# A change to a kernel

A Trainium2 kernel in Tile for eight cores. Each change is traced through the code before it is run; then its result is given, and at the end why.

## The inputs

From the reference program:

~~~python
kernel_name = 'mk_xattn_ffn_d1_seqx_r8_c1fb85'
~~~

The reference program's inputs, by name, type and shape, before any split over the cores:

~~~text
x: bfloat16 [32, 64, 128]
ctx_768: bfloat16 [32, 64, 96]
L0_xattn_Wq: bfloat16 [128, 128]
L0_xattn_Wk: bfloat16 [128, 96]
L0_xattn_Wv: bfloat16 [128, 96]
L0_xattn_Wo: bfloat16 [128, 128]
L0_ffn_Wr: bfloat16 [128, 8]
L0_ffn_W1: bfloat16 [8, 128, 512]
L0_ffn_b1: bfloat16 [8, 512]
L0_ffn_W2: bfloat16 [8, 512, 128]
L0_ffn_b2: bfloat16 [8, 128]
~~~

## The kernel

This version passes the check below.

~~~python
import numpy as np
import ml_dtypes
import concourse.bass as bass
from concourse import mybir
BF = mybir.dt.bfloat16
F16 = mybir.dt.float16
F32 = mybir.dt.float32
I32 = mybir.dt.int32
ALU = mybir.AluOpType
ACTF = mybir.ActivationFunctionType
AX = mybir.AxisListType
ET = mybir.EngineType
ROWS = ("core_a", "core_b", "hbm")
E, F, D, H, DK, CAP = 8, 512, 128, 16, 8, 64
SLOTS = E * CAP
STEP = 128
SCALE = float(DK) ** -0.5
SAFE = 1e25
def input_shard_spec():
    return {"x": (ROWS, None, None), "ctx_768": (ROWS, None, None)}
def _consts():
    upper = np.triu(np.ones((128, 128)), 1)
    base = np.tile(np.arange(8) * STEP, (128, 1))
    expand = np.zeros((128, SLOTS))
    for e in range(E):
        expand[e::32, e * CAP : (e + 1) * CAP] = 1
    return np.concatenate([upper, base, expand], 1).astype(ml_dtypes.bfloat16)
def _scalars():
    p = np.arange(128)
    mask = np.stack([(p % 32 // 8 == j) for j in range(4)], 1)
    key = np.stack([STEP * (2 * ch + p // 64) + p % 64 for ch in range(4)], 1)
    e = np.arange(8)
    weight = np.tile(np.concatenate([STEP * e, STEP * (7 - e)]), (128, 1))
    misc = np.stack([p < 64, p >= 64, 64 + p % 64, STEP * p], 1)
    return np.concatenate([mask, key, weight, misc], 1).astype(np.float32)
def kernel(tc, ins, outs):
    nc = tc.nc
    x, ctx, out = ins["x"], ins["ctx_768"], outs[0]
    Wq, Wk, Wv, Wo = (ins["L0_xattn_W" + n] for n in "qkvo")
    Wr, W1, b1, W2, b2 = (ins["L0_ffn_" + n] for n in ("Wr", "W1", "b1", "W2", "b2"))
    V, A, T, G = nc.vector, nc.scalar, nc.tensor, nc.gpsimd
    cst_d = nc.inline_tensor(_consts(), name="cst")
    cf_d = nc.inline_tensor(_scalars(), name="cf")
    with (
        tc.sbuf_pool(name="sb", bufs=1) as sb,
        tc.psum_pool(name="ps", bufs=1) as ps,
        tc.manual_schedule(engines={ET.PE, ET.Activation, ET.DVE, ET.Pool}),
    ):
        def S(shape, dt=BF, name=None):
            return sb.tile(shape, dt, name=name, tag=name)
        banks = [ps.tile([128, 512], F32, name=f"bank{i}", tag=f"bank{i}") for i in range(8)]
        def P(bank, off, shape, name=None):
            n = int(np.prod(shape[1:]))
            v = banks[bank][0 : shape[0], off // 4 : off // 4 + n]
            dims = "abcd"[: len(shape) - 1]
            if len(shape) > 2:
                v = v.rearrange(f"p ({' '.join(dims)}) -> p {' '.join(dims)}", **dict(zip(dims, shape[1:])))
            return v
        def transpose(dst, src, rows=None):
            T.matmul(dst, lhsT=src, rhs=eye[:], start=True, stop=True)
        nc.scalar.preload_act_table_set("natural_log_exp_and_others")
        ct = S([128, 2, 96], BF, "ct")
        eye = S([128, 128], BF, "eye")
        G.memset(eye[:], 0.0)
        G.affine_select(out=eye[:], in_=eye[:], compare_op=ALU.not_equal, fill=1.0, base=0, pattern=[[-1, 128]],
                        channel_multiplier=1)
        xt = S([128, 2, 128], BF, "xt")
        nc.sync.dma_start(out=xt[:], in_=x[:, :, :].flatten_outer_dims().rearrange("(p t) d -> p t d", p=128))
        nc.sync.dma_start(out=ct[:], in_=ctx[:, :, :].flatten_outer_dims().rearrange("(p t) d -> p t d", p=128))
        wq, wk, wv, wo = S([128, 128], BF, "wq"), S([128, 96], BF, "wk"), S([128, 96], BF, "wv"), S([128, 128], BF, "wo")
        wr = S([128, 8], BF, "wr")
        for t, w in ((wk, Wk), (wq, Wq), (wv, Wv), (wo, Wo), (wr, Wr)):
            nc.sync.dma_start(out=t[:], in_=w[:, :])
        w1 = S([128, E, F], BF, "w1")
        nc.sync.dma_start(out=w1[:], in_=W1[:, :, :].rearrange("e d f -> d e f"))
        w2 = S([128, E, 4, D], BF, "w2")
        nc.sync.dma_start(out=w2[:], in_=W2[:, :, :].rearrange("e (p c) d -> p e c d", c=4))
        b1t = S([128, F], BF, "b1t")
        for c in range(4):
            nc.sync.dma_start(out=b1t[32 * c : 32 * c + 8, :], in_=b1[:, :])
        b2t = S([40, D], BF, "b2t")
        for c in range(2):
            nc.sync.dma_start(out=b2t[32 * c : 32 * c + 8, :], in_=b2[:, :])
        cf = S([128, 28], F32, "cf")
        G.dma_start(out=cf[:], in_=cf_d[:, :])
        cst = S([128, 128 + 8 + SLOTS], BF, "cst")
        G.dma_start(out=cst[:], in_=cst_d[:, :])
        upper, base, expand = cst[:, 0:128], cst[:, 128:136], cst[:, 136 : 136 + SLOTS]
        mask, slotid, weight, misc = cf[:, 0:4], cf[:, 4:8], cf[:, 8:24], cf[:, 24:28]
        iota = S([128, E, CAP], F16, "iota")
        G.iota(iota[:], pattern=[[STEP, E], [1, CAP]], base=0, channel_multiplier=0, allow_small_or_imprecise_dtypes=True)
        slots = S([128, 4, 256], F16, "slots")
        for k in range(2):
            G.iota(slots[64 * k : 64 * k + 64], pattern=[[2 * STEP, 4], [0, 256]], base=k * STEP, channel_multiplier=1,
                   allow_small_or_imprecise_dtypes=True)
        eye16 = S([128, 128], F16, "eye16")
        G.tensor_copy(out=eye16[:], in_=eye[:])
        eye32 = S([128, 128], F32, "eye32")
        G.tensor_copy(out=eye32[:], in_=eye[:])
        ones = S([128, 128], BF, "ones")
        V.memset(ones[:], 1.0)
        eps = S([128, 1], F32, "eps")
        V.memset(eps[:], 1e-5)
        vaug = S([128, 2, H, 2, 9], BF, "vaug")
        V.memset(vaug[:], 0.0)
        for b2_ in range(2):
            V.memset(vaug[64 * b2_ : 64 * b2_ + 64, :, :, b2_, 8:9], 1.0)
        ic = S([128, 2, 128], BF, "ic")
        V.tensor_scalar(out=ic[:, 1], in0=eye[:], scalar1=-1.0 / 128, scalar2=None, op0=ALU.add)
        V.tensor_copy(out=ic[:, 0], in_=eye[:])
        cen = ic[:, 1]
        every = S([128, 8, 2, 128], BF, "every")
        mine = S([128, 2, 128], BF, "mine")
        def warm(n, bank, cols=64, off=0):
            for _ in range(n):
                T.matmul(banks[bank][:, off : off + cols], lhsT=ones[:], rhs=ones[:, 0:cols], start=True, stop=True)
        def warm64(n, bank, cols=128, off=256):
            for _ in range(n):
                for k in range(2):
                    T.matmul(banks[bank][64 * k : 64 * k + 64, off : off + cols], lhsT=ones[:, 0:64], rhs=ones[:, 0:cols],
                             start=True, stop=True, tile_position=(0, 64 * k))
        xTp, cTp = P(0, 0, [128, 2, 128]), P(1, 0, [96, 2, 128])
        wkTp, wqTp, wvTp = P(2, 0, [96, 128]), P(3, 0, [128, 128]), P(1, 1024, [96, 128])
        xcp, kp, qp, rbc, vp = P(0, 0, [128, 2, 128]), P(4, 0, [128, 256]), P(5, 0, [128, 256]), P(6, 0, [128, 256]), P(7, 0, [128, 2, 128])
        sp = [P(g, 0, [128, 2, 4, 64]) for g in range(4)]
        xT = S([128, 2, 128], BF, "xT")
        xc = S([128, 4, 2, 32], BF, "xc")
        cT = S([96, 4, 2, 32], BF, "cT")
        wqT, wkT, wvT = S([128, 128], BF, "wqT"), S([96, 128], BF, "wkT"), S([96, 128], BF, "wvT")
        kT = S([128, 256], BF, "kT")
        km = S([128, 4, 256], BF, "km")
        qs = S([128, 256], F32, "qs")
        qT = S([128, 256], BF, "qT")
        st = S([128, 2, 6], F32, "st")
        mv = S([128, 2, 2], F32, "mv")
        rstd = S([128, 2], F32, "rstd")
        dg = S([128, 2, 128], BF, "dg")
        PT = S([128, 4, 2, 4, 64], BF, "PT")
        warm(33, 7)
        for t in range(2):
            V.bn_stats(out=st[:, t, :], in_=xt[:, t, :])
            transpose(xTp[:, t, :], xt[:, t, :])
        for t in range(2):
            V.bn_aggr(out=mv[:, t, :], in_=st[:, t, :])
        A.copy(out=xT[:], in_=xTp[:])
        warm(4, 7)
        for t in range(2):
            transpose(cTp[:, t, :], ct[:, t, :])
        A.activation(out=rstd[:], in_=mv[:, :, 1], func=ACTF.Ln, bias=eps[:])
        A.copy(out=cT[:], in_=cTp[:].rearrange("d t (b q) -> d b t q", b=4))
        warm(1, 7)
        transpose(wkTp[:], wk[:])
        T.matmul(xcp[:].rearrange("d t k -> d (t k)"), lhsT=cen, rhs=xT[:].rearrange("d t k -> d (t k)"), start=True, stop=True)
        V.tensor_copy(out=wkT[:], in_=wkTp[:])
        transpose(wqTp[:], wq[:])
        A.activation(out=rstd[:], in_=rstd[:], func=ACTF.Exp, scale=-0.5)
        A.copy(out=xc[:], in_=xcp[:].rearrange("d t (b q) -> d b t q", b=4))
        V.tensor_copy(out=wqT[:], in_=wqTp[:])
        warm(4, 7)
        T.matmul(kp[:], lhsT=wkT[:], rhs=cT[:].rearrange("d b t q -> d (b t q)"), start=True, stop=True)
        warm(2, 7)
        for t in range(2):
            V.tensor_scalar(out=dg[:, t, :], in0=eye[:], scalar1=rstd[:, t : t + 1], scalar2=None, op0=ALU.mult)
        A.copy(out=kT[:], in_=kp[:])
        T.matmul(qp[:], lhsT=wqT[:], rhs=xc[:].rearrange("d b t q -> d (b t q)"), start=True, stop=True)
        T.matmul(rbc[:], lhsT=ones[:], rhs=dg[:].rearrange("k t (b q) -> k b t q", b=4), start=True, stop=True)
        warm(2, 7)
        transpose(wvTp[:], wv[:])
        A.copy(out=qs[:], in_=qp[:])
        def mask_k(eng, j):
            if eng is A:
                A.activation(out=km[:, j, :], in_=kT[:], func=ACTF.Copy, scale=mask[:, j : j + 1])
            elif eng is G:
                G.tensor_tensor(out=km[:, j, :], in0=kT[:], in1=mask[:, j : j + 1].to_broadcast([128, 256]), op=ALU.mult)
            else:
                V.tensor_scalar(out=km[:, j, :], in0=kT[:], scalar1=mask[:, j : j + 1], scalar2=None, op0=ALU.mult)
        mask_k(G, 3)
        mask_k(V, 0)
        mask_k(V, 1)
        mask_k(A, 2)
        A.copy(out=wvT[:], in_=wvTp[:])
        V.tensor_tensor(out=qT[:], in0=rbc[:], in1=qs[:], op=ALU.mult)
        warm(9, 5)
        for j in range(4):
            for bp in range(2):
                for b2_ in range(2):
                    cs = slice(128 * bp + 64 * b2_, 128 * bp + 64 * b2_ + 64)
                    for g in range(4):
                        r = slice(32 * g, 32 * g + 32)
                        T.matmul(sp[g][64 * b2_ : 64 * b2_ + 64, bp, j], lhsT=km[r, j, cs], rhs=qT[r, cs],
                                 start=True, stop=True, tile_position=(32 * g, 64 * b2_))
        for p in range(2):
            T.matmul(vp[:, p, :], lhsT=cT[:, 2 * p : 2 * p + 2].rearrange("d b t q -> d (b t q)"), rhs=wvT[:],
                     start=True, stop=True)
        for g in range(4):
            A.activation(out=PT[:, g], in_=sp[g], func=ACTF.Exp, scale=SCALE)
        for b2_ in range(2):
            r = slice(64 * b2_, 64 * b2_ + 64)
            V.tensor_copy(out=vaug[r, :, :, b2_, 0:8], in_=vp[r].rearrange("k b (h d) -> k b h d", h=H))
        woP, rp, wop = P(6, 0, [128, 256]), P(6, 1024, [128, 8]), P(7, 0, [128, 8])
        T.matmul(woP[:], lhsT=wo[:], rhs=ic[:].rearrange("k a o -> k (a o)"), start=True, stop=True)
        T.matmul(rp, lhsT=cen, rhs=wr[:], start=True, stop=True)
        wrh = S([128, 2, 8], BF, "wrh")
        V.tensor_copy(out=wrh[:, 0, :], in_=rp)
        V.tensor_tensor(out=wrh[:, 1, :], in0=rp, in1=wrh[:, 0, :], op=ALU.subtract)
        wox = S([128, 256], BF, "wox")
        V.tensor_copy(out=wox[:], in_=woP[:])
        wowr = S([128, 8], BF, "wowr")
        po = [P(4 + i, 0, [128, 8, 2, 9]) for i in range(2)]
        oTp = [P(2 + i, 0, [128, 128]) for i in range(2)]
        o = S([128, 2, H, 8], BF, "o")
        rden = S([128, H, 2], F32, "rden")
        cum, lg = P(7, 0, [128, 2, 8]), P(0, 0, [128, 2, 8])
        x1c = [P(1, 0, [128, 128]), P(4, 0, [128, 128])]
        def acc(out, lhsT, rhs, start, stop=False, pos=None):
            kw = {} if pos is None else {"tile_position": pos}
            T.matmul(out, lhsT=lhsT, rhs=rhs, start=start, stop=stop, skip_group_check=True, **kw)
        def o_transpose(hh):
            for b2_ in range(2):
                T.matmul(oTp[b2_][64 * hh : 64 * hh + 64], lhsT=o[:, b2_, 8 * hh : 8 * hh + 8].rearrange("q h d -> q (h d)"),
                         rhs=eye[:], start=True, stop=True, tile_position=(0, 64 * hh))
        def pv(g):
            hh = g // 2
            for j in range(4):
                h = 4 * g + j
                for bp in range(2):
                    T.matmul(po[hh][64 * bp : 64 * bp + 64, h % 8].rearrange("q b d -> q (b d)"), lhsT=PT[:, g, bp, j, :],
                             rhs=vaug[:, bp, h].rearrange("k b d -> k (b d)"), start=True, stop=True,
                             tile_position=(0, 64 * bp))
        def normalise(hh):
            hs = slice(8 * hh, 8 * hh + 8)
            V.reciprocal(out=rden[:, hs], in_=po[hh][:, :, :, 8])
            V.tensor_tensor(out=o[:, :, hs].rearrange("q b h d -> q h b d"), in0=po[hh][:, :, :, 0:8],
                            in1=rden[:, hs].unsqueeze(3).to_broadcast([128, 8, 2, 8]), op=ALU.mult)
        for g in range(4):
            pv(g)
            if g < 3:
                warm64((5, 3, 5)[g], 5)
            if g == 1:
                T.matmul(wop, lhsT=wo[:], rhs=wrh[:, 0, :], start=True, stop=False)
                T.matmul(wop, lhsT=wo[:], rhs=wrh[:, 1, :], start=False, stop=True)
                V.tensor_copy(out=wowr[:], in_=wop)
            if g % 2 == 1:
                normalise(g // 2)
        o_transpose(0)
        warm64(6, 2)
        o_transpose(1)
        for t in range(2):
            acc(lg[:, t, :], xT[:, t, :], wrh[:, 0, :], t == 0)
            acc(lg[:, t, :], xT[:, t, :], wrh[:, 1, :], False)
        for t in range(2):
            acc(x1c[t], xT[:, t, :], ic[:, 1], True)
            acc(cum[:, t, :], eye[:], base, t == 0)
        bad = S([128, 34], BF, "bad")
        rok = S([128, 2, 32], F32, "rok")
        rd = rden[:].rearrange("p h b -> p (h b)")
        G.tensor_scalar(out=rok[:, 0], in0=rd, scalar1=1.0 / SAFE, scalar2=-512.0, op0=ALU.is_ge, op1=ALU.mult)
        G.tensor_scalar(out=rok[:, 1], in0=rd, scalar1=SAFE, scalar2=None, op0=ALU.is_le)
        G.tensor_tensor(out=rok[:, 0], in0=rok[:, 0], in1=rok[:, 1], op=ALU.mult)
        G.tensor_scalar(out=bad[:, 0:32], in0=rok[:, 0], scalar1=512.0, scalar2=None, op0=ALU.add)
        oT = S([128, 2, 2, 2, 32], BF, "oT")
        def o_evac():
            for b2_, cp in ((0, A.copy), (1, V.tensor_copy)):
                cp(out=oT[:, :, :, b2_, :].rearrange("i t b q -> i b t q"),
                   in_=oTp[b2_].rearrange("i (b t q) -> i b t q", b=2, t=2))
        o_evac()
        def oTt(t):
            return oT[:, t].rearrange("i b c q -> i (b c q)")
        acc(x1c[0], oTt(0), wox[:, 128:256], False, True)
        for t in range(2):
            acc(lg[:, t, :], oTt(t), wowr[:], False, True)
        acc(x1c[1], oTt(1), wox[:, 128:256], False, True)
        warm(8, 5, 128, 256)
        mx = S([128, 2], F32, "mx")
        V.tensor_reduce(out=mx[:], in_=lg[:], axis=AX.X, op=ALU.max)
        oh = S([128, 2, 8], BF, "oh")
        V.tensor_tensor(out=oh[:], in0=lg[:], in1=mx[:].unsqueeze(2).to_broadcast([128, 2, 8]), op=ALU.is_equal)
        tie = S([128, 2, 4], F32, "tie")
        cnt = P(6, 1024, [128, 8])
        for t in range(2):
            acc(cnt, ones[:], oh[:, t, :], t == 0, t == 1)
        acc(cum[:, 0, :], upper, oh[:, 0, :], False, True)
        acc(cum[:, 1, :], ones[:], oh[:, 0, :], False)
        acc(cum[:, 1, :], upper, oh[:, 1, :], False, True)
        dlt = S([128, 2, 8], F32, "dlt")
        V.tensor_tensor(out=dlt[:], in0=lg[:], in1=mx[:].unsqueeze(2).to_broadcast([128, 2, 8]), op=ALU.subtract)
        ssq = S([128, 2], F32, "ssq")
        sqs = S([128, 2, 128], BF, "sqs")
        xl = S([128, 2, 128], BF, "xl")
        key = S([128, 2], F32, "key")
        scr = S([128, 2, 8], F32, "scr")
        rstd2 = S([128, 2], F32, "rstd2")
        for t in range(2):
            A.activation(out=sqs[:, t], in_=x1c[t], func=ACTF.Square, scale=128.0 ** -0.5, accum_out=ssq[:, t : t + 1])
        A.activation(out=rstd2[:], in_=ssq[:], func=ACTF.Ln, bias=eps[:])
        A.activation(out=rstd2[:], in_=rstd2[:], func=ACTF.Exp, scale=-0.5)
        V.tensor_copy(out=xl[:, 0], in_=x1c[0])
        nc.scalar.preload_act_table_set("gelu_and_others")
        ovw = S([128, 2, 8], F32, "ovw")
        ovi = S([128, 2], I32, "ovi")
        vb = S([128, 2], F32, "vb")
        same = S([128, 1], F32, "same")
        def rank(t):
            V.scalar_tensor_tensor(out=scr[:, t], in0=cum[:, t], scalar=1.0, in1=oh[:, t], op0=ALU.mult, op1=ALU.mult,
                                   accum_out=key[:, t : t + 1])
        V.scalar_tensor_tensor(out=ovw[:], in0=cnt.unsqueeze(1).to_broadcast([128, 2, 8]), scalar=float(CAP),
                               in1=weight.rearrange("p (k e) -> p k e", k=2), op0=ALU.is_gt, op1=ALU.mult)
        rank(0)
        V.tensor_reduce(out=ovi[:], in_=ovw[:], axis=AX.X, op=ALU.max)
        rank(1)
        V.tensor_copy(out=xl[:, 1], in_=x1c[1])
        w1o, w2o = S([128, 2, F], BF, "w1o"), S([128, 2, 4, D], BF, "w2o")
        _, eid = nc.values_load_multi_w_load_instructions(ovi[0:1, 0:2], engines=[ET.SP], min_val=0, max_val=7 * STEP,
                                                          skip_runtime_bounds_check_because="a maximum of weights 0..7*STEP")
        row = [eid[0], 7 * STEP - eid[1]]
        for k in range(2):
            nc.sync.dma_start(out=w1o[:, k, :], in_=W1[:, :, :].rearrange("e d f -> (e d) f")[bass.ds(row[k], 128), :])
        for k in range(2):
            nc.sync.dma_start(out=w2o[:, k].rearrange("p c d -> p (c d)"),
                              in_=W2[:, :, :].rearrange("e (p c) d -> (e p) (c d)", c=4)[bass.ds(row[k], 128), :])
        pm = S([128, 2, SLOTS], BF, "pm")
        cut = [slice(0, 320), slice(320, 512)]
        gp = [P(4, 0, [128, 320]), P(5, 0, [128, 192])]
        xs = S([128, SLOTS], BF, "xs")
        h = S([128, 4, SLOTS], BF, "h")
        b1v = b1t[:].rearrange("e (p c) -> e c p", c=4)
        w1v = w1[:].rearrange("d e (p c) -> d e c p", c=4)
        hp = [P(c, 0, [128, SLOTS]) for c in range(4)]
        for c in range(4):
            T.matmul(hp[c], lhsT=b1v[32 * c : 32 * c + 8, c, :], rhs=expand[32 * c : 32 * c + 8, :], start=True, stop=False,
                     tile_position=(32 * c, 0))
        keyp = P(7, 1024, [128, 2, 128])
        key16 = S([128, 2], F16, "key16")
        G.tensor_copy(out=key16[:], in_=key[:])
        for t in range(2):
            acc(keyp[:, t], key16[:, t : t + 1].to_broadcast([128, 128]), eye16[:], False, True)
        yp = P(6, 0, [128, 2, 128])
        for t in range(2):
            acc(yp[:, t], xT[:, t, :], ic[:, 0], False)
            acc(yp[:, t], oTt(t), wox[:, 0:128], False)
        ind = S([8, 2], BF, "ind")
        expo = S([8, 128], BF, "expo")
        dio = S([128, 2, CAP], F16, "dio")
        pmo = S([128, 2, 2, CAP], BF, "pmo")
        keyo = S([128, 1], F32, "keyo")
        keyt = S([128, 2], F32, "keyt")
        th = S([128, 2, 8], F32, "th")
        t1 = S([128, 2, 8], F32, "t1")
        sm = S([128, 2], F32, "sm")
        keyb = S([128, 2, 128], F16, "keyb")
        for t in range(2):
            V.tensor_scalar(out=pm[:, t, :], in0=iota[:].rearrange("p e s -> p (e s)"), scalar1=key[:, t : t + 1],
                            scalar2=rstd2[:, t : t + 1], op0=ALU.is_equal, op1=ALU.mult)
            for i in range(2):
                T.matmul(gp[i], lhsT=xl[:, t, :], rhs=pm[:, t, cut[i]], start=(t == 0), stop=(t == 1))
        vd = S([128, 2], F32, "vd")
        hpo = P(7, 0, [128, 4, 128])
        V.tensor_copy(out=keyb[:], in_=keyp)
        G.tensor_copy(out=vb[:, 0:1], in_=ovi[:, 0:1])
        G.tensor_scalar(out=vb[:, 1:2], in0=ovi[:, 1:2], scalar1=-1.0, scalar2=float(7 * STEP), op0=ALU.mult, op1=ALU.add)
        G.tensor_scalar(out=ind[:], in0=vb[0:8], scalar1=misc[0:8, 3:4], scalar2=None, op0=ALU.is_equal)
        G.tensor_copy(out=expo[:].rearrange("p (k s) -> p k s", k=2), in_=ind[:].unsqueeze(2).to_broadcast([8, 2, CAP]))
        G.tensor_tensor(out=dlt[:], in0=dlt[:], in1=rstd2[:].unsqueeze(2).to_broadcast([128, 2, 8]), op=ALU.mult)
        V.scalar_tensor_tensor(out=dio[:], in0=iota[:, 0:1, :].to_broadcast([128, 2, CAP]), scalar=float(CAP),
                               in1=vb[:].unsqueeze(2).to_broadcast([128, 2, CAP]), op0=ALU.add, op1=ALU.add)
        for c in range(4):
            acc(hpo[:, c, :], b1v[0:8, c, :], expo[0:8], c == 0)
        A.copy(out=xs[:, cut[0]], in_=gp[0])
        V.tensor_copy(out=xs[:, cut[1]], in_=gp[1])
        A.activation(out=th[:], in_=dlt[:], func=ACTF.Tanh, scale=0.5)
        G.tensor_scalar(out=same[:], in0=vb[:, 0:1], scalar1=vb[:, 1:2], scalar2=4096.0, op0=ALU.is_equal, op1=ALU.mult)
        G.tensor_copy(out=vd[:, 0:1], in_=vb[:, 0:1])
        G.tensor_tensor(out=vd[:, 1:2], in0=same[:], in1=vb[:, 1:2], op=ALU.add)
        G.tensor_scalar(out=t1[:], in0=th[:], scalar1=-1.0, scalar2=1.0, op0=ALU.mult, op1=ALU.add)
        G.tensor_tensor(out=keyt[:], in0=misc[:, 0:2], in1=vd[:], op=ALU.mult)
        G.tensor_tensor(out=keyo[:], in0=keyt[:, 0:1], in1=keyt[:, 1:2], op=ALU.add)
        G.tensor_tensor(out=keyo[:], in0=keyo[:], in1=misc[:, 2:3], op=ALU.add)
        for t in range(2):
            V.tensor_scalar(out=pmo[:, t], in0=dio[:], scalar1=key[:, t : t + 1], scalar2=rstd2[:, t : t + 1],
                            op0=ALU.is_equal, op1=ALU.mult)
        def up(c):
            for e in range(E):
                T.matmul(hp[c][:, e * CAP : (e + 1) * CAP], lhsT=w1v[:, e, c, :], rhs=xs[:, e * CAP : (e + 1) * CAP],
                         start=False, stop=(e == E - 1))
            A.activation(out=h[:, c, :], in_=hp[c], func=ACTF.Gelu)
        gpo = P(6, 1536, [128, 128])
        xso = S([128, 128], BF, "xso")
        up(0)
        up(1)
        for t in range(2):
            acc(gpo, xl[:, t, :], pmo[:, t].rearrange("p k s -> p (k s)"), False, t == 1)
        up(2)
        up(3)
        V.tensor_copy(out=xso[:], in_=gpo)
        V.reciprocal(out=t1[:], in_=t1[:])
        V.tensor_reduce(out=sm[:], in_=t1[:], axis=AX.X, op=ALU.add)
        G.tensor_scalar(out=sm[:], in0=sm[:], scalar1=2.0, scalar2=-8.0, op0=ALU.mult, op1=ALU.add)
        G.tensor_tensor(out=sm[:], in0=sm[:], in1=rstd2[:], op=ALU.mult)
        psc = S([128, 2], BF, "psc")
        with nc.allow_low_precision("bf16 matmul operand"):
            V.reciprocal(out=psc[:], in_=sm[:])
        G.tensor_tensor(out=tie[:], in0=oh[:, :, 0:4], in1=oh[:, :, 4:8], op=ALU.add)
        G.tensor_tensor(out=tie[:, :, 0:2], in0=tie[:, :, 0:2], in1=tie[:, :, 2:4], op=ALU.add)
        G.tensor_tensor(out=tie[:, :, 0:1], in0=tie[:, :, 0:1], in1=tie[:, :, 1:2], op=ALU.add)
        G.tensor_scalar(out=bad[:, 32:34], in0=tie[:, :, 0], scalar1=512.0, scalar2=-512.0, op0=ALU.mult, op1=ALU.add)
        pmT = S([128, 5, 2, 128], BF, "pmT")
        V.tensor_tensor(out=pmT[:, 0:4].rearrange("p c t k -> p c (t k)"),
                        in0=keyb[:].rearrange("p t k -> p (t k)").unsqueeze(1).to_broadcast([128, 4, 256]), in1=slots[:],
                        op=ALU.is_equal)
        V.tensor_scalar(out=pmT[:, 4], in0=keyb[:], scalar1=keyo[:], scalar2=None, op0=ALU.is_equal)
        c4, s4 = S([1, 42], F32, "c4"), S([1, 1], F32, "s4")
        flag = S([1, 1], I32, "flag")
        row = P(6, 1024, [1, 42])
        op = [P(4 + i, 0, [128, 2, 128]) for i in range(2)]
        os_ = S([128, 5, 128], BF, "os_")
        for ch in (0, 2, 1, 3):
            i = 32 * (ch // 2)
            r = slice(i, i + 8)
            acc(op[ch // 2][:, ch % 2, :], expand[r, 128 * ch : 128 * ch + 128], b2t[r], ch % 2 == 0, pos=(i, 0))
        def down(c, i):
            for ch in (2 * i, 2 * i + 1):
                for k in range(2):
                    e = 2 * ch + k
                    acc(op[ch // 2][64 * k : 64 * k + 64, ch % 2, :], h[:, c, e * CAP : (e + 1) * CAP], w2[:, e, c, :],
                        False, c == 3, (0, 64 * k))
        def unsort(ch):
            for t in range(2):
                acc(yp[:, t], pmT[:, ch, t, :], os_[:, ch, :], False, ch == 4)
        opo, psp = P(1, 0, [128, 128]), P(2, 0, [128, 5])
        ho = S([128, 4, 128], BF, "ho")
        psl = S([128, 5], F32, "psl")
        def up_ov():
            for c in range(4):
                for k in range(2):
                    acc(hpo[:, c, CAP * k : CAP * k + CAP], w1o[:, k, :].rearrange("d (p c) -> d c p", c=4)[:, c, :],
                        xso[:, CAP * k : CAP * k + CAP], False, True)
            A.activation(out=ho[:], in_=hpo, func=ACTF.Gelu)
        for c in range(4):
            for k in range(2):
                acc(hpo[:, c, CAP * k : CAP * k + CAP], w1o[:, k, :].rearrange("d (p c) -> d c p", c=4)[:, c, :],
                    xso[:, CAP * k : CAP * k + CAP], False, True)
        A.activation(out=ho[:], in_=hpo, func=ACTF.Gelu)
        acc(opo, expo[0:8], b2t[0:8], True)
        for ch in range(5):
            for t in range(2):
                lhsT = pmo[:, t].rearrange("p k s -> p (k s)") if ch == 4 else pm[:, t, 128 * ch : 128 * ch + 128]
                acc(psp[:, ch : ch + 1], lhsT, psc[:, t : t + 1], ch + t == 0, t == 1)
        V.tensor_copy(out=psl[:], in_=psp)
        acc(P(6, 1056, [64, 34]), ones[:, 0:64], bad[:], False, True)
        V.tensor_scalar(out=c4[:], in0=row, scalar1=2.0 * CAP, scalar2=4.0, op0=ALU.is_gt, op1=ALU.mult)
        V.scalar_tensor_tensor(out=c4[:], in0=row, scalar=float(CAP), in1=c4[:], op0=ALU.is_gt, op1=ALU.add, accum_out=s4[:])
        V.tensor_scalar(out=flag[:], in0=s4[:], scalar1=3.0, scalar2=None, op0=ALU.is_ge)
        for i in range(2):
            for c in range(4):
                down(c, i)
            if i == 0:
                V.tensor_tensor(out=os_[:, 0:2], in0=op[0], in1=psl[:, 0:2].unsqueeze(2).to_broadcast([128, 2, 128]), op=ALU.mult)
        A.activation(out=os_[:, 2], in_=op[1][:, 0], func=ACTF.Copy, scale=psl[:, 2:3])
        V.tensor_scalar(out=os_[:, 3], in0=op[1][:, 1], scalar1=psl[:, 3:4], scalar2=None, op0=ALU.mult)
        for c in range(4):
            for k in range(2):
                acc(opo[64 * k : 64 * k + 64, :], ho[:, c, CAP * k : CAP * k + CAP], w2o[:, k, c, :], False, c == 3, (0, 64 * k))
        A.activation(out=os_[:, 4], in_=opo, func=ACTF.Copy, scale=psl[:, 4:5])
        for ch in range(5):
            unsort(ch)
        slow = nc.values_load(flag[0:1, 0:1], engines=[ET.PE, ET.Activation, ET.DVE], min_val=0, max_val=1,
                              skip_runtime_bounds_check_because="a comparison")
        A.copy(out=mine[:], in_=yp)
        with tc.If(slow, preferred_fallthrough_block=False):
            Pq = S([128, 4, 2, 4, 64], BF, "Pq")
            sS = S([128, 2, 4, 64], F32, "sS")
            smx = S([128, 2, 4], F32, "smx")
            for g in range(4):
                r = slice(32 * g, 32 * g + 32)
                for j in range(4):
                    for bp in range(2):
                        for b2_ in range(2):
                            cs = slice(128 * bp + 64 * b2_, 128 * bp + 64 * b2_ + 64)
                            T.matmul(sp[g][64 * b2_ : 64 * b2_ + 64, bp, j], lhsT=qT[r, cs], rhs=km[r, j, cs],
                                     start=True, stop=True, tile_position=(32 * g, 64 * b2_))
                V.tensor_reduce(out=smx[:], in_=sp[g], axis=AX.X, op=ALU.max)
                V.tensor_tensor(out=sS[:], in0=sp[g], in1=smx[:].unsqueeze(3).to_broadcast([128, 2, 4, 64]), op=ALU.subtract)
                A.activation(out=Pq[:, g], in_=sS[:], func=ACTF.Exp, scale=SCALE)
                for j in range(4):
                    for bp in range(2):
                        for b2_ in range(2):
                            r = slice(64 * b2_, 64 * b2_ + 64)
                            T.matmul(sp[g][r, bp, j], lhsT=Pq[r, g, bp, j], rhs=eye[r, r], start=True, stop=True,
                                     tile_position=(64 * b2_, 64 * b2_))
                V.tensor_copy(out=PT[:, g], in_=sp[g])
            for g in range(4):
                pv(g)
            for hh in range(2):
                normalise(hh)
                o_transpose(hh)
            o_evac()
            for t in range(2):
                acc(lg[:, t, :], xT[:, t, :], wrh[:, 0, :], t == 0)
                acc(lg[:, t, :], xT[:, t, :], wrh[:, 1, :], False)
                acc(lg[:, t, :], oTt(t), wowr[:], False, True)
                acc(x1c[t], xT[:, t, :], ic[:, 1], True)
                acc(x1c[t], oTt(t), wox[:, 128:256], False, True)
            V.tensor_reduce(out=mx[:], in_=lg[:], axis=AX.X, op=ALU.max)
            first = S([128, 2, 8], F32, "first")
            fmx = S([128, 2], F32, "fmx")
            mx8 = mx[:].unsqueeze(2).to_broadcast([128, 2, 8])
            V.tensor_tensor(out=first[:], in0=lg[:], in1=mx8, op=ALU.is_equal)
            V.tensor_tensor(out=dlt[:], in0=lg[:], in1=mx8, op=ALU.subtract)
            V.scalar_tensor_tensor(out=first[:], in0=weight[:, 8:16].unsqueeze(1).to_broadcast([128, 2, 8]), scalar=1.0,
                                   in1=first[:], op0=ALU.add, op1=ALU.mult)
            V.tensor_reduce(out=fmx[:], in_=first[:], axis=AX.X, op=ALU.max)
            V.tensor_tensor(out=first[:], in0=first[:], in1=fmx[:].unsqueeze(2).to_broadcast([128, 2, 8]), op=ALU.is_equal)
            for t in range(2):
                A.activation(out=sqs[:, t], in_=x1c[t], func=ACTF.Square, accum_out=ssq[:, t : t + 1])
            A.activation(out=rstd2[:], in_=ssq[:], func=ACTF.Ln, scale=1.0 / 128, bias=eps[:])
            A.activation(out=rstd2[:], in_=rstd2[:], func=ACTF.Exp, scale=-0.5)
            for t in range(2):
                V.tensor_scalar(out=xl[:, t], in0=x1c[t], scalar1=rstd2[:, t : t + 1], scalar2=None, op0=ALU.mult)
                A.activation(out=th[:, t], in_=dlt[:, t], func=ACTF.Exp, scale=rstd2[:, t : t + 1],
                             accum_out=sm[:, t : t + 1])
            V.reciprocal(out=sm[:], in_=sm[:])
            V.tensor_tensor(out=first[:], in0=first[:], in1=sm[:].unsqueeze(2).to_broadcast([128, 2, 8]), op=ALU.mult)
            xnp, x1p = P(5, 0, [128, 2, 128]), P(7, 0, [128, 2, 128])
            xnT = S([128, 2, 128], BF, "xnT")
            res = S([128, 2, 128], F32, "res")
            hs_ = S([128, 4, 256], BF, "hs_")
            for t in range(2):
                transpose(xnp[:, t, :], xl[:, t, :])
                acc(x1p[:, t, :], xT[:, t, :], ic[:, 0], t == 0)
                acc(x1p[:, t, :], oTt(t), wox[:, 0:128], False, True)
            V.tensor_copy(out=xnT[:], in_=xnp)
            V.tensor_copy(out=res[:], in_=x1p)
            for e in range(E):
                sel = expand[0:8, e * CAP : e * CAP + 1]
                for c in range(4):
                    T.matmul(hp[c][:, 0:256], lhsT=b1v[0:8, c, :], rhs=sel.to_broadcast([8, 256]), start=True, stop=False)
                    T.matmul(hp[c][:, 0:256], lhsT=w1v[:, e, c, :], rhs=xnT[:].rearrange("d t k -> d (t k)"), start=False,
                             stop=True)
                    A.activation(out=hs_[:, c], in_=hp[c][:, 0:256], func=ACTF.Gelu)
                for t in range(2):
                    T.matmul(op[t][:, 0], lhsT=sel.to_broadcast([8, 128]), rhs=b2t[0:8], start=True, stop=False)
                    for c in range(4):
                        T.matmul(op[t][:, 0], lhsT=hs_[:, c, 128 * t : 128 * t + 128], rhs=w2[:, e, c, :], start=False,
                                 stop=(c == 3))
                    V.scalar_tensor_tensor(out=res[:, t], in0=op[t][:, 0], scalar=first[:, t, e : e + 1], in1=res[:, t],
                                           op0=ALU.mult, op1=ALU.add)
            A.copy(out=mine[:], in_=res[:])
        ovw_ = out[:, :, :].flatten_outer_dims().rearrange("(r p t) d -> p r t d", r=8, p=128)
        with tc.collective(replica_groups=[list(range(8))], shared_outs=[every[:]], sems=4) as cc:
            for i in range(4):
                r = slice(32 * i, 32 * i + 32)
                cc.remote_dma_broadcast_einops(every[r], mine[r], remote_sem=cc.sems[i], repeat="R p t f -> S p R t f")
            for i in range(4):
                r = slice(32 * i, 32 * i + 32)
                cc.wait_inc(cc.sems[i], 16, acquire=[every[r]])
                (nc.sync, nc.scalar)[i % 2].dma_start(out=ovw_[r], in_=every[r])
~~~

## The check

Each version is built for the chip and then run in the instruction-level simulator with its race detector on. The run must end, and the outputs must be finite and agree with the reference within bounds. A version can fail by a data race, a semaphore race, a deadlock, NaN or inf, wrong values, a read of memory that it has not written, or a refusal by the build. The simulator fills memory that was never written with NaN and refuses most reads of bytes that still belong to an earlier tile. Tile gives a tile its slot at its first write; tiles of one tag take their slots in the order in which the code first writes them, while other ready work may be reordered; a deadlock over slots is found when the kernel is built. The race detector takes semaphore waits and drains, with what follows from them, as order. Queue order serves between TensorE's matmuls and transposes, except in the row-tile case below; on another engine it does not order a compute instruction's write after an earlier compute instruction's read, whatever the distance. It also counts as data races, when nothing orders them, two engines on one PSUM bank and 32-partition quadrant, reads included; two matmuls from different row tiles of one tiling mode into one bank and quadrant; and two Pool instructions in which different Q7 cores both read or both write the same 16 partitions, the cores being counted from each operand's start partition. A wait on an engine's compute instruction covers its earlier compute instructions. Most reads of SBUF or PSUM bytes last written under another tensor's name are refused, padding included.

## Change 1, to the kernel above

~~~diff
--- before.py
+++ after.py
@@ -251,7 +251,7 @@
         for t in range(2):
             acc(x1c[t], xT[:, t, :], ic[:, 1], True)
             acc(cum[:, t, :], eye[:], base, t == 0)
-        bad = S([128, 34], BF, "bad")
+        bad = S([128, 32], BF, "bad")
         rok = S([128, 2, 32], F32, "rok")
         rd = rden[:].rearrange("p h b -> p (h b)")
         G.tensor_scalar(out=rok[:, 0], in0=rd, scalar1=1.0 / SAFE, scalar2=-512.0, op0=ALU.is_ge, op1=ALU.mult)
@@ -275,10 +275,10 @@
         V.tensor_reduce(out=mx[:], in_=lg[:], axis=AX.X, op=ALU.max)
         oh = S([128, 2, 8], BF, "oh")
         V.tensor_tensor(out=oh[:], in0=lg[:], in1=mx[:].unsqueeze(2).to_broadcast([128, 2, 8]), op=ALU.is_equal)
-        tie = S([128, 2, 4], F32, "tie")
         cnt = P(6, 1024, [128, 8])
         for t in range(2):
             acc(cnt, ones[:], oh[:, t, :], t == 0, t == 1)
+        acc(P(6, 1056, [128, 32]), ones[:], bad[:], False, True)
         acc(cum[:, 0, :], upper, oh[:, 0, :], False, True)
         acc(cum[:, 1, :], ones[:], oh[:, 0, :], False)
         acc(cum[:, 1, :], upper, oh[:, 1, :], False, True)
@@ -373,11 +373,6 @@
         G.tensor_tensor(out=vd[:, 1:2], in0=same[:], in1=vb[:, 1:2], op=ALU.add)
         G.tensor_scalar(out=t1[:], in0=th[:], scalar1=-1.0, scalar2=1.0, op0=ALU.mult, op1=ALU.add)
         G.tensor_tensor(out=keyt[:], in0=misc[:, 0:2], in1=vd[:], op=ALU.mult)
-        G.tensor_tensor(out=keyo[:], in0=keyt[:, 0:1], in1=keyt[:, 1:2], op=ALU.add)
-        G.tensor_tensor(out=keyo[:], in0=keyo[:], in1=misc[:, 2:3], op=ALU.add)
-        for t in range(2):
-            V.tensor_scalar(out=pmo[:, t], in0=dio[:], scalar1=key[:, t : t + 1], scalar2=rstd2[:, t : t + 1],
-                            op0=ALU.is_equal, op1=ALU.mult)
         def up(c):
             for e in range(E):
                 T.matmul(hp[c][:, e * CAP : (e + 1) * CAP], lhsT=w1v[:, e, c, :], rhs=xs[:, e * CAP : (e + 1) * CAP],
@@ -391,26 +386,27 @@
             acc(gpo, xl[:, t, :], pmo[:, t].rearrange("p k s -> p (k s)"), False, t == 1)
         up(2)
         up(3)
-        V.tensor_copy(out=xso[:], in_=gpo)
         V.reciprocal(out=t1[:], in_=t1[:])
         V.tensor_reduce(out=sm[:], in_=t1[:], axis=AX.X, op=ALU.add)
-        G.tensor_scalar(out=sm[:], in0=sm[:], scalar1=2.0, scalar2=-8.0, op0=ALU.mult, op1=ALU.add)
-        G.tensor_tensor(out=sm[:], in0=sm[:], in1=rstd2[:], op=ALU.mult)
-        psc = S([128, 2], BF, "psc")
-        with nc.allow_low_precision("bf16 matmul operand"):
-            V.reciprocal(out=psc[:], in_=sm[:])
-        G.tensor_tensor(out=tie[:], in0=oh[:, :, 0:4], in1=oh[:, :, 4:8], op=ALU.add)
-        G.tensor_tensor(out=tie[:, :, 0:2], in0=tie[:, :, 0:2], in1=tie[:, :, 2:4], op=ALU.add)
-        G.tensor_tensor(out=tie[:, :, 0:1], in0=tie[:, :, 0:1], in1=tie[:, :, 1:2], op=ALU.add)
-        G.tensor_scalar(out=bad[:, 32:34], in0=tie[:, :, 0], scalar1=512.0, scalar2=-512.0, op0=ALU.mult, op1=ALU.add)
+        V.tensor_copy(out=xso[:], in_=gpo)
         pmT = S([128, 5, 2, 128], BF, "pmT")
         V.tensor_tensor(out=pmT[:, 0:4].rearrange("p c t k -> p c (t k)"),
                         in0=keyb[:].rearrange("p t k -> p (t k)").unsqueeze(1).to_broadcast([128, 4, 256]), in1=slots[:],
                         op=ALU.is_equal)
+        G.tensor_scalar(out=sm[:], in0=sm[:], scalar1=2.0, scalar2=-8.0, op0=ALU.mult, op1=ALU.add)
+        G.tensor_tensor(out=sm[:], in0=sm[:], in1=rstd2[:], op=ALU.mult)
+        G.tensor_tensor(out=keyo[:], in0=keyt[:, 0:1], in1=keyt[:, 1:2], op=ALU.add)
+        G.tensor_tensor(out=keyo[:], in0=keyo[:], in1=misc[:, 2:3], op=ALU.add)
+        for t in range(2):
+            V.tensor_scalar(out=pmo[:, t], in0=dio[:], scalar1=key[:, t : t + 1], scalar2=rstd2[:, t : t + 1],
+                            op0=ALU.is_equal, op1=ALU.mult)
+        psc = S([128, 2], BF, "psc")
+        with nc.allow_low_precision("bf16 matmul operand"):
+            V.reciprocal(out=psc[:], in_=sm[:])
         V.tensor_scalar(out=pmT[:, 4], in0=keyb[:], scalar1=keyo[:], scalar2=None, op0=ALU.is_equal)
-        c4, s4 = S([1, 42], F32, "c4"), S([1, 1], F32, "s4")
+        c4, s4 = S([1, 40], F32, "c4"), S([1, 2], F32, "s4")
         flag = S([1, 1], I32, "flag")
-        row = P(6, 1024, [1, 42])
+        row = P(6, 1024, [1, 40])
         op = [P(4 + i, 0, [128, 2, 128]) for i in range(2)]
         os_ = S([128, 5, 128], BF, "os_")
         for ch in (0, 2, 1, 3):
@@ -446,21 +442,23 @@
                 lhsT = pmo[:, t].rearrange("p k s -> p (k s)") if ch == 4 else pm[:, t, 128 * ch : 128 * ch + 128]
                 acc(psp[:, ch : ch + 1], lhsT, psc[:, t : t + 1], ch + t == 0, t == 1)
         V.tensor_copy(out=psl[:], in_=psp)
-        acc(P(6, 1056, [64, 34]), ones[:, 0:64], bad[:], False, True)
+        V.tensor_reduce(out=s4[:, 1:2], in_=cnt[0:1], axis=AX.X, op=ALU.add)
         V.tensor_scalar(out=c4[:], in0=row, scalar1=2.0 * CAP, scalar2=4.0, op0=ALU.is_gt, op1=ALU.mult)
-        V.scalar_tensor_tensor(out=c4[:], in0=row, scalar=float(CAP), in1=c4[:], op0=ALU.is_gt, op1=ALU.add, accum_out=s4[:])
-        V.tensor_scalar(out=flag[:], in0=s4[:], scalar1=3.0, scalar2=None, op0=ALU.is_ge)
+        V.scalar_tensor_tensor(out=c4[:], in0=row, scalar=float(CAP), in1=c4[:], op0=ALU.is_gt, op1=ALU.add,
+                               accum_out=s4[:, 0:1])
+        V.tensor_scalar(out=s4[:, 1:2], in0=s4[:, 1:2], scalar1=256.0, scalar2=None, op0=ALU.is_gt)
+        V.scalar_tensor_tensor(out=flag[:], in0=s4[:, 0:1], scalar=3.0, in1=s4[:, 1:2], op0=ALU.is_ge, op1=ALU.max)
         for i in range(2):
             for c in range(4):
                 down(c, i)
             if i == 0:
                 V.tensor_tensor(out=os_[:, 0:2], in0=op[0], in1=psl[:, 0:2].unsqueeze(2).to_broadcast([128, 2, 128]), op=ALU.mult)
         A.activation(out=os_[:, 2], in_=op[1][:, 0], func=ACTF.Copy, scale=psl[:, 2:3])
-        V.tensor_scalar(out=os_[:, 3], in0=op[1][:, 1], scalar1=psl[:, 3:4], scalar2=None, op0=ALU.mult)
+        A.activation(out=os_[:, 3], in_=op[1][:, 1], func=ACTF.Copy, scale=psl[:, 3:4])
         for c in range(4):
             for k in range(2):
                 acc(opo[64 * k : 64 * k + 64, :], ho[:, c, CAP * k : CAP * k + CAP], w2o[:, k, c, :], False, c == 3, (0, 64 * k))
-        A.activation(out=os_[:, 4], in_=opo, func=ACTF.Copy, scale=psl[:, 4:5])
+        V.tensor_scalar(out=os_[:, 4], in0=opo, scalar1=psl[:, 4:5], scalar2=None, op0=ALU.mult)
         for ch in range(5):
             unsort(ch)
         slow = nc.values_load(flag[0:1, 0:1], engines=[ET.PE, ET.Activation, ET.DVE], min_val=0, max_val=1,
~~~

### Trace

1. The diff, hunk by hunk.
 - Hunk 1: `bad` shrinks from [128, 34] to [128, 32] bf16.
 - Hunk 2: `tie` is dropped. A matmul of `ones` with `bad` into bank 6, byte 1056, 32 columns, is added after the `cnt` matmuls.
 - Hunk 3: the two Pool writes of `keyo` and the two DVE writes of `pmo` are removed from before `def up`.
 - Hunk 4: the `xso` copy moves below the `t1` reciprocal and `sm` reduction. The Pool `tie` work goes. The two Pool writes of `sm` and the `keyo`, `pmo` and `psc` writes now follow the first `pmT` write. `c4` and `row` become 40 wide, and `s4` becomes [1, 2].
 - Hunk 5: the late 34-column matmul goes. A DVE sum of `cnt` is added, and `flag` is built from two tests. The `os_` evacuations of columns 3 and 4 swap engines.

2. Hunks 1 and 2, the early matmul. Does `bad` have every column written first? The Pool line `G.tensor_scalar(out=bad[:, 0:32], ...)` writes all 32 columns and stands before `o_evac()`, so it precedes the new `acc(P(6, 1056, [128, 32]), ones[:], bad[:], False, True)`. Pool to PE is a tracked dependency, and Tile emits its wait.

3. Does the flagless matmul add onto stale data? Bank 6 holds 512 fp32 columns. `cnt` is at 1024/4 = 256 to 263, and the new output is at 1056/4 = 264 to 295. The first `cnt` matmul has start = (t == 0), over 128 partitions. The Trainium skill's PSUM page says such a matmul clears the bits of the whole 2 KiB bank on the quadrants written, and that a later flagless matmul overwrites where the bit is clear. The second `cnt` matmul sets only columns 256 to 263. Columns 264 to 295 are therefore clear and get overwritten. `yp` uses 0 to 255 and `gpo` uses 384 to 511, so nothing overlaps. This closes.

4. Lifetime of `cnt` and `row`. `row = P(6, 1024, [1, 40])` covers columns 256 to 295, which is exactly `cnt` plus the 32 columns. Both are written before the reads in hunk 5. The 40-wide `c4` matches.

5. Hunk 3 and hunk 4, `pmo`. Where are its readers and writers in the new text? Going down the file:
 - `pmo = S([128, 2, 2, CAP], BF, "pmo")` creates the tile, with no write.
 - Hunk 3 deletes `V.tensor_scalar(out=pmo[:, t], in0=dio[:], ...)` from its place after the `keyt` multiply.
 - `up(0)` and `up(1)` follow.
 - Then comes the loop `acc(gpo, xl[:, t, :], pmo[:, t].rearrange("p k s -> p (k s)"), False, t == 1)`. It is a context line of hunk 4, so it is unchanged and unmoved.
 - Then `up(2)`, `up(3)`, the `t1` reciprocal, the `sm` reduction, the `xso` copy from `gpo`, the `pmT[:, 0:4]` write, the Pool lines, and only then `V.tensor_scalar(out=pmo[:, t], ...)`.

6. Could the printed gap hide another write of `pmo`? Hunk 3 covers old lines 373 to 383 and hunk 4 begins at old line 391. The lines between are the body of `up`, `gpo`, `xso`, `up(0)`, `up(1)` and the loop header, all present in the full kernel. None writes `pmo`. The offset also agrees: five lines removed takes 391 to 386.

7. The two trips of the loop. At t = 0 the moving operand is `pmo[:, 0]`, 128 columns of bf16, and nothing has been written there. At t = 1 it is `pmo[:, 1]`, likewise. The block runs under `tc.manual_schedule` with PE and DVE listed. Could the scheduler move the DVE write ahead of the PE read? Dependencies are recorded in trace order: the read comes first and the write after it, so the tracked relation makes the later DVE write wait for the PE read. No producer edge leads to the matmul. The read meets a tile without a first write, hence without contents, on every schedule.

8. What would the values be otherwise? `gpo` feeds `xso`, which feeds `hpo`, `ho`, `opo` and `os_[:, 4]`, then `yp`. NaN there would reach the output, but the matmul's operand read comes first. The unwritten read is thus the earlier event.

9. `keyo`. Its Pool writes precede both `pmT[:, 4]` and any other reader, and `keyt` is written above hunk 4. Nothing is read early.

10. `psc` and `sm`. The DVE reduction writes `sm`, Pool rewrites it twice, and the DVE reciprocal reads it afterwards. `psc` is first read by the `psp` matmuls further down. The order holds.

11. Hunk 5, the flag. `V.tensor_reduce(out=s4[:, 1:2], in_=cnt[0:1], ...)` reads one PSUM input on DVE, which is legal. `s4[:, 0:1]` gets the accumulator output, and `s4[:, 1:2]` is then compared against 256. Without ties the eight counts sum to 2 × 128 = 256, so the test gives 0. The last line takes the maximum of two 0/1 values into int32. Both inputs start at partition 0. It is sound.

12. The swapped evacuations. `A.activation(out=os_[:, 3], in_=op[1][:, 1], ...)` reads bank 5, and the DVE line reads `opo` in bank 1. Both are legal PSUM readers, and each has its producers before it.

13. Weighing. The flag rework, the early `bad` matmul and the engine swap all close. The moved `pmo` writes do not: the `gpo` matmuls between `up(1)` and `up(2)` read `pmo` with no earlier write under any name, certain on every schedule. The forecast is a refused read of unwritten memory, with NaN in the output only as a downstream consequence.

Verdict before the run: it reads memory that it has not written, or goes out of bounds (chance of passing: 3 in 100).

### Result

The version read memory that it had not written, or went out of bounds.

~~~text
concourse.bass_interp.WorkerFailure: Worker process crashed during simulation: 1 (exit code 1), 2 (exit code 1), 3 (exit code 1), 4 (exit code 1), 5 (exit code 1), 6 (exit code 1), 7 (exit code 1), 8 (exit code 1)
Worker 1 raised RuntimeError: Attempt to read data for sbuf tensor pmo_524 (id: 75) accessed memory that's uninitialized
(The other workers' errors are in this exception's `raised`, and on stderr.)
~~~

## Trying a fix

Steps 5 to 7 found it: the unwritten SBUF tensor `pmo_524` is `pmo`, read by the `gpo` matmuls before its two DVE writes. Those writes must precede that loop; just above `gpo` their inputs `dio`, `key` and `rstd2` exist. The `keyo` move can stay.

~~~diff
--- before.py
+++ after.py
@@ -379,4 +379,7 @@
                          start=False, stop=(e == E - 1))
             A.activation(out=h[:, c, :], in_=hp[c], func=ACTF.Gelu)
+        for t in range(2):
+            V.tensor_scalar(out=pmo[:, t], in0=dio[:], scalar1=key[:, t : t + 1], scalar2=rstd2[:, t : t + 1],
+                            op0=ALU.is_equal, op1=ALU.mult)
         gpo = P(6, 1536, [128, 128])
         xso = S([128, 128], BF, "xso")
@@ -398,7 +401,4 @@
         G.tensor_tensor(out=keyo[:], in0=keyt[:, 0:1], in1=keyt[:, 1:2], op=ALU.add)
         G.tensor_tensor(out=keyo[:], in0=keyo[:], in1=misc[:, 2:3], op=ALU.add)
-        for t in range(2):
-            V.tensor_scalar(out=pmo[:, t], in0=dio[:], scalar1=key[:, t : t + 1], scalar2=rstd2[:, t : t + 1],
-                            op0=ALU.is_equal, op1=ALU.mult)
         psc = S([128, 2], BF, "psc")
         with nc.allow_low_precision("bf16 matmul operand"):
~~~

With both halves of `pmo` written before the `gpo` loop, the matmuls gain a producer to wait for, and the later `psp` readers are served too. No tile or space is added, and the DVE order of these writes is that of the passing kernel. What remains is a fault hidden so far: the early `bad` matmul in bank 6 or the two-part `flag`. Both were recounted and look sound, so a pass is likely. Chance of passing: 90 in 100.

The patched version passed the check.

The run confirms that the patch cures the fault in the simulator, though the patched version was not run on a chip. Both halves of `pmo` are written before the `gpo` loop reads them, with no order beyond what that read needs. The patch gives up the later place of the two `pmo` writes and keeps the later `keyo` writes. The early `bad` matmul and the new `flag` passed only together with the rest.

## Why change 1 failed

The rule is the check's own: most reads of memory the version has not written are refused, the `gpo` matmuls' read of `pmo` among them. Before the change the `pmo` loop stood above `def up`, so the `gpo` matmuls had a DVE producer to wait for.

On a chip (not run) the matmul would multiply whatever bytes lay in that SBUF, and `gpo`, `xso`, `hpo`, `ho`, `opo` and finally `yp` would take the result, so the harm is real.

The trace in hindsight. The forecast was right. Step 5 decided it; step 6 ruled out a hidden write and step 7 a reordering.

The patched version passes with hunks 1, 2 and 5 unchanged. For the check that settles the early `bad` matmul, the new flag and the swapped `os_` evacuations as parts of the whole version; none of them was run alone.

To carry over. When a change moves a write down past other work, list every reader of that buffer between its old and new places; a reader left above the new place reads unwritten memory if nothing earlier wrote those bytes, and their older contents otherwise, since Tile orders by the code's sequence.
